# A change to a kernel

A Trainium2 kernel in Tile for eight cores. Each change is traced through the code before it is run; then its result is given, and at the end why.

## The inputs

From the reference program:

~~~python
kernel_name = 'mk_xattn_seq_d1_seqx_r4_c0a098'
~~~

The reference program's inputs, by name, type and shape, before any split over the cores:

~~~text
x: bfloat16 [2, 1024, 256]
ctx_768: bfloat16 [2, 154, 192]
L0_xattn_ln1_g: bfloat16 [256]
L0_xattn_ln1_b: bfloat16 [256]
L0_xattn_ln2_g: bfloat16 [256]
L0_xattn_ln2_b: bfloat16 [256]
L0_xattn_ln3_g: bfloat16 [256]
L0_xattn_ln3_b: bfloat16 [256]
L0_xattn_sa_wq: bfloat16 [256, 1024]
L0_xattn_sa_wk: bfloat16 [256, 1024]
L0_xattn_sa_wv: bfloat16 [256, 1024]
L0_xattn_sa_wo: bfloat16 [1024, 256]
L0_xattn_sa_bo: bfloat16 [256]
L0_xattn_ca_wq: bfloat16 [256, 1024]
L0_xattn_ca_wk: bfloat16 [192, 1024]
L0_xattn_ca_wv: bfloat16 [192, 1024]
L0_xattn_ca_wo: bfloat16 [1024, 256]
L0_xattn_ca_bo: bfloat16 [256]
L0_xattn_ff_w1: bfloat16 [256, 2048]
L0_xattn_ff_b1: bfloat16 [2048]
L0_xattn_ff_w2: bfloat16 [1024, 256]
L0_xattn_ff_b2: bfloat16 [256]
~~~

## The kernel

This version passes the check below.

~~~python
import contextlib
import functools
import concourse.bass as bass
from concourse import masks, mybir
from concourse.kernels.custom_comms.operand import DstId, remote_transfer
from concourse.libnrt import (
    TRN2_NUM_CORES_PER_NODE,
    PhysicalAddress,
    get_dma_mask_from_physical,
    logical_to_physical_core_id,
)
BF = mybir.dt.bfloat16
F32 = mybir.dt.float32
ACT = mybir.ActivationFunctionType
ALU = mybir.AluOpType
NODE = TRN2_NUM_CORES_PER_NODE
CHIP = [list(range(8))]
EPS = 1e-5
NH = 16
VW = 65
KW = 512
CW = KW + 2 * 4 * VW
XK = 2 * 154
XW = XK + 2 * 4 * VW
def input_shard_spec():
    return {
        "x": ("core_a", ("core_b", "hbm"), None),
        "ctx_768": ("core_a", None, None),
        "L0_xattn_ca_wk": (None, ("core_b", "hbm")),
        "L0_xattn_ca_wv": (None, ("core_b", "hbm")),
    }
@functools.cache
def phys_table(node):
    return tuple(logical_to_physical_core_id(lg, node, trn_type="TRN2") for lg in range(NODE))
@functools.cache
def routes(node, lg, targets):
    ps = phys_table(node)
    per = min(16, min(bin(get_dma_mask_from_physical(ps[lg], ps[t])).count("1") for t in targets)) // len(targets)
    taken, out = 0, []
    for t in targets:
        free = get_dma_mask_from_physical(ps[lg], ps[t]) & ~taken
        mine = [e for e in range(16) if free >> e & 1][:per]
        assert len(mine) == per
        m = sum(1 << e for e in mine)
        taken |= m
        out.append((t, m))
    return tuple(out)
def arms_n():
    return NODE if phys_table(0) == phys_table(1) else 4 * NODE
def send_to(node, lg, targets, src, dst_of):
    ps = phys_table(node)
    res = []
    for t, m in routes(node, lg, targets):
        pa = PhysicalAddress.from_phys(ps[t])
        dst, sem = dst_of(t)
        res.append(
            remote_transfer(
                dst_ids=[DstId(rid=pa.rid, pnc=pa.pnc)], dma_engine_mask=m, remote_sem=sem, src=src, dst=dst
            )
        )
    return res
def kernel(tc, ins, outs):
    nc = tc.nc
    I = {k.replace("L0_xattn_", ""): v for k, v in ins.items()}
    out = outs[0]
    SYNC = mybir.DependencyInfo(mybir.DependencyClass.Sync, mybir.DependencyReason.DATA)
    ENG = mybir.EngineType
    with (
        tc.sbuf_pool(name="const", bufs=1) as cp,
        tc.sbuf_pool(name="work", bufs=3) as wp,
        tc.psum_pool(name="psc", bufs=2) as pss,
        tc.psum_pool(name="psa", bufs=2) as psa,
        tc.psum_pool(name="psm", bufs=2) as psm,
        contextlib.ExitStack() as stack,
    ):
        x_sb = cp.tile([128, 2, 256], BF, name="x_sb")
        nc.sync.dma_start(out=x_sb[:], in_=I["x"].rearrange("o (t p) d -> p (o t) d", p=128))
        vec1 = cp.tile([4, 128], BF, name="vec1")
        for i, n in enumerate(("ln1_g", "ln1_b")):
            nc.scalar.dma_start(out=vec1[2 * i : 2 * i + 2, :], in_=I[n].rearrange("(a b) -> a b", b=128))
        wqkv = cp.tile([128, 3, 2, 1024], BF, name="wqkv")
        WQ = ("sa_wk", "sa_wq", "sa_wv")
        for lo, hi in ((0, 256), (256, 1024)):
            for j, n in enumerate(WQ):
                nc.sync.dma_start(out=wqkv[:, j, :, lo:hi], in_=I[n].rearrange("(k p) n -> p k n", p=128)[:, :, lo:hi])
        ctx_sb = cp.tile([77, 2, 192], BF, name="ctx_sb")
        cwk = cp.tile([96, 2, 256], BF, name="cwk")
        cwv = cp.tile([96, 2, 256], BF, name="cwv")
        nc.sync.dma_start(out=ctx_sb[:], in_=I["ctx_768"].rearrange("o (t p) d -> p (o t) d", p=77))
        nc.sync.dma_start(out=cwk[:], in_=I["ca_wk"].rearrange("(k p) n -> p k n", p=96))
        nc.sync.dma_start(out=cwv[:], in_=I["ca_wv"].rearrange("(k p) n -> p k n", p=96))
        vec2 = cp.tile([24, 128], BF, name="vec2")
        bo = cp.tile([128, 3, 256], BF, name="bo")
        wo = cp.tile([128, 8, 256], BF, name="wo")
        cwq = cp.tile([128, 2, 1024], BF, name="cwq")
        cwo = cp.tile([128, 8, 256], BF, name="cwo")
        w1 = cp.tile([128, 2, 2048], BF, name="w1")
        w2 = cp.tile([128, 8, 256], BF, name="w2")
        def late_loads(after):
            dmas = []
            for i, n in enumerate(("ln2_g", "ln2_b", "ln3_g", "ln3_b")):
                dmas.append((vec2[2 * i : 2 * i + 2, :], I[n].rearrange("(a b) -> a b", b=128)))
            dmas.append((vec2[8:24, :], I["ff_b1"].rearrange("(a b) -> a b", b=128)))
            for j, n in enumerate(("sa_bo", "ca_bo", "ff_b2")):
                dmas.append((bo[:, j], I[n][:].unsqueeze(0).to_broadcast([128, 256])))
            dmas += [
                (wo[:], I["sa_wo"].rearrange("(k p) n -> p k n", p=128)),
                (cwq[:], I["ca_wq"].rearrange("(k p) n -> p k n", p=128)),
                (cwo[:], I["ca_wo"].rearrange("(k p) n -> p k n", p=128)),
                (w1[:], I["ff_w1"].rearrange("(k p) n -> p k n", p=128)),
                (w2[:], I["ff_w2"].rearrange("(k p) n -> p k n", p=128)),
            ]
            for o, i in dmas:
                d = nc.sync.dma_start(out=o, in_=i)
                tc.add_manual_dep(d.ins, after.ins.name, SYNC, reason="after the exchange starts")
        warm = cp.tile([128, 512], BF, name="warm")
        nc.vector.memset(warm[:], 0.0)
        ident = cp.tile([128, 128], BF, name="ident")
        masks.make_identity(nc, ident[:])
        neghalf = cp.tile([128, 2], F32, name="neghalf")
        nc.gpsimd.memset(neghalf[:], -0.5)
        nc.scalar.preload_act_table(ACT.Exp)
        def ps1(shape, dt=F32):
            return psm.tile(shape, dt, tag="m", name="m")
        def heat(ap, n):
            for _ in range(n):
                nc.tensor.matmul(ap, lhsT=warm[:, 0:128], rhs=warm[:], start=True, stop=True, skip_group_check=True)
        def pacc():
            return psa.tile([128, 512], F32, tag="acc", name="acc")
        def psc():
            return pss.tile([128, 2, 512], F32, tag="sc", name="sc")
        vec1T = cp.tile([128, 4], F32, name="vec1T")
        vec2T = cp.tile([128, 24], F32, name="vec2T")
        def ln_stats(src, name):
            st = wp.tile([128, 6], F32, tag="st", name="st")
            nc.vector.bn_stats(out=st[:], in_=src)
            mv = wp.tile([128, 2], F32, tag="mv", name="mv")
            nc.vector.bn_aggr(out=mv[:], in_=st[:])
            ve = wp.tile([128, 1], F32, tag="ve", name="ve")
            nc.vector.tensor_scalar(out=ve[:], in0=mv[:, 1:2], scalar1=EPS, scalar2=None, op0=ALU.add)
            rs = wp.tile([128, 1], F32, tag="rs", name="rs")
            nc.gpsimd.tensor_tensor(out=rs[:], in0=ve[:], in1=neghalf[:, 0:1], op=ALU.pow)
            xh = wp.tile([128, 256], BF, tag="xh", name="xh")
            nc.vector.tensor_scalar(
                out=xh[:], in0=src, scalar1=mv[:, 0:1], scalar2=rs[:], op0=ALU.subtract, op1=ALU.mult
            )
            return xh
        def ln_stats2():
            mv = wp.tile([128, 2, 2], F32, tag="mv2", name="mv2")
            for t in range(2):
                st = wp.tile([128, 6], F32, tag="st", name="st")
                nc.vector.bn_stats(out=st[:], in_=x_sb[:, t])
                nc.vector.bn_aggr(out=mv[:, t], in_=st[:])
            ve = wp.tile([128, 2], F32, tag="ve2", name="ve2")
            nc.vector.tensor_scalar(out=ve[:], in0=mv[:, :, 1], scalar1=EPS, scalar2=None, op0=ALU.add)
            rs = wp.tile([128, 2], F32, tag="rs2", name="rs2")
            nc.gpsimd.tensor_tensor(out=rs[:], in0=ve[:], in1=neghalf[:], op=ALU.pow)
            res = []
            for t in range(2):
                xh = wp.tile([128, 256], BF, tag="xh", name="xh")
                nc.vector.tensor_scalar(out=xh[:], in0=x_sb[:, t], scalar1=mv[:, t, 0:1], scalar2=rs[:, t : t + 1],
                                        op0=ALU.subtract, op1=ALU.mult)
                res.append(xh)
            return res
        def ln_T(xh, g, b, hT, col, act=False):
            if act:
                tps = [ps1([128, 128], BF), psa.tile([128, 128], BF, tag="acc", name="acc")]
            else:
                tp = ps1([128, 2, 128], BF)
                tps = [tp[:, k] for k in range(2)]
            for k in range(2):
                nc.tensor.transpose(tps[k][:], xh[:, k * 128 : k * 128 + 128], ident[:])
            for k in range(2):
                o = hT[:, k, col : col + 128]
                if act and k:
                    nc.scalar.activation(out=o, in_=tps[k][:], func=ACT.Identity, scale=g[:, k : k + 1], bias=b[:, k : k + 1])
                else:
                    nc.vector.tensor_scalar(out=o, in0=tps[k][:], scalar1=g[:, k : k + 1], scalar2=b[:, k : k + 1],
                                            op0=ALU.mult, op1=ALU.add)
        qT = [cp.tile([128, 2, 256], BF, name=f"qT{c}") for c in range(4)]
        kv = [cp.tile([128, CW], BF, name=f"kv{c}") for c in range(4)]
        kvr = [[cp.tile([128, CW], BF, name=f"kvr{c}{i}") for i in range(3)] for c in range(4)]
        gath = [cp.tile([128, 7, 256], BF, name=f"gath{t}") for t in range(2)]
        hT = cp.tile([128, 2, 256], BF, name="hT")
        def kv_views(ap):
            kt = ap[:, 0:KW].rearrange("p (r n) -> p r n", r=2)
            va = ap[:, KW:CW].rearrange("p (t h e) -> p t h e", t=2, h=4)
            return kt, va
        for c in range(4):
            nc.gpsimd.memset(kv_views(kv[c])[1][:, :, :, 64:65], 1.0)
        kxo = cp.tile([128, XW], BF, name="kxo")
        kx = [cp.tile([128, XW], BF, name=f"kx{c}") for c in range(4)]
        def kx_views(ap):
            return (ap[:, 0:XK].rearrange("p (r n) -> p r n", r=2),
                    ap[0:77, XK:XW].rearrange("p (t h e) -> p t h e", t=2, h=4))
        def proj_k(c, j=0, dst=None, eng=None):
            kp = ps1([128, 2, 256]) if j == 0 else pacc()[:].rearrange("p (r n) -> p r n", r=2)
            for r in range(2):
                for k in range(2):
                    lo = c * 256 + r * 128
                    nc.tensor.matmul(kp[:, r], lhsT=wqkv[:, j, k, lo : lo + 128], rhs=hT[:, k],
                                     start=(k == 0), stop=(k == 1))
            if j == 0:
                nc.vector.tensor_copy(out=kv_views(kv[c])[0], in_=kp[:])
            elif c == 0:
                nc.scalar.copy(out=qT[c][:], in_=kp[:])
            else:
                nc.vector.tensor_copy(out=qT[c][:], in_=kp[:])
        def proj_v(c):
            va = kv_views(kv[c])[1]
            vp = ps1([128, 2, 256])
            for t in range(2):
                for k in range(2):
                    nc.tensor.matmul(vp[:, t], lhsT=hT[:, k, t * 128 : t * 128 + 128],
                                     rhs=wqkv[:, 2, k, c * 256 : c * 256 + 256], start=(k == 0), stop=(k == 1))
            src = vp[:].rearrange("p t (h e) -> p t h e", h=4)
            if c == 0:
                return nc.vector.tensor_copy(out=va[:, :, :, 0:64], in_=src)
            return nc.scalar.copy(out=va[:, :, :, 0:64], in_=src)
        ctxT = cp.tile([96, 2, 154], BF, name="ctxT")
        def f_vec2():
            vps = ps1([128, 24], BF)
            nc.tensor.transpose(vps[:], vec2[:], ident[0:24, 0:24])
            nc.vector.tensor_copy(out=vec2T[:], in_=vps[:])
        def f_ctxT():
            cps = ps1([96, 2, 2, 78], BF)
            for k in range(2):
                for t in range(2):
                    nc.tensor.transpose(cps[:, k, t, 0:77], ctx_sb[:, t, k * 96 : k * 96 + 96], ident[0:77, 0:77])
            nc.vector.tensor_copy(out=ctxT[:].rearrange("p k (t n) -> p k t n", t=2), in_=cps[:, :, :, 0:77])
        def f_k2():
            kp = ps1([128, 2, 154])
            for r in range(2):
                for k in range(2):
                    nc.tensor.matmul(kp[:, r], lhsT=cwk[:, k, r * 128 : r * 128 + 128],
                                     rhs=ctxT[:, k], start=(k == 0), stop=(k == 1))
            nc.vector.tensor_copy(out=kx_views(kxo)[0], in_=kp[:])
        def f_v2():
            vp = ps1([77, 2, 256])
            for t in range(2):
                for k in range(2):
                    nc.tensor.matmul(vp[:, t], lhsT=ctxT[:, k, t * 77 : t * 77 + 77], rhs=cwv[:, k],
                                     start=(k == 0), stop=(k == 1))
            nc.vector.tensor_copy(out=kx_views(kxo)[1][:, :, :, 0:64], in_=vp[:].rearrange("p t (h e) -> p t h e", h=4))
        class Chunk:
            def __init__(self, qsel, ksel, vsel, part, oT, c):
                self.q, self.k, self.v, self.part, self.oT, self.c = qsel, ksel, vsel, part, oT, c
                self.acc = None
                self.pts = {}
            def qk(self, u, items):
                n = len(items)
                part = self.part
                sc = psc()
                for s, (r, kt) in enumerate(items):
                    for hh in range(2):
                        lo = hh * 64
                        nc.tensor.matmul(sc[0:part, hh, s * 128 : s * 128 + 128],
                                         lhsT=self.k(r, kt)[lo : lo + 64], rhs=self.q(r)[lo : lo + 64],
                                         start=True, stop=True)
                pt = wp.tile([128, 2, 512], BF, tag="pt", name="pt", bufs=12)
                nc.scalar.activation(out=pt[0:part], in_=sc[0:part], func=ACT.Exp, scale=0.125)
                self.pts[u] = (pt, items)
            def pv(self, u, last=False):
                first = self.acc is None
                if first:
                    self.acc = pacc()
                pt, items = self.pts.pop(u)
                for s, (r, kt) in enumerate(items):
                    for hh in range(2):
                        idx = r * 2 + hh
                        nc.tensor.matmul(self.acc[:, idx * VW : idx * VW + VW],
                                         lhsT=pt[0 : self.part, hh, s * 128 : s * 128 + 128], rhs=self.v(r, kt, hh),
                                         start=first, stop=last and s >= len(items) - 2, skip_group_check=True)
                        first = False
            def norm(self):
                a = self.acc[:, 0 : 4 * VW].rearrange("p (h e) -> p h e", e=VW)
                rr = wp.tile([128, 4], F32, tag="r", name="r")
                nc.vector.reciprocal(out=rr[:], in_=a[:, :, 64])
                self.o = wp.tile([128, 256], BF, tag="o", name="o")
                nc.vector.tensor_tensor(
                    out=self.o[:].rearrange("p (h e) -> p h e", e=64), in0=a[:, :, 0:64],
                    in1=rr[:].unsqueeze(2).to_broadcast([128, 4, 64]), op=ALU.mult,
                )
            def trans(self):
                tp = ps1([128, 2, 128], BF)
                for j in range(2):
                    nc.tensor.transpose(tp[:, j], self.o[:, j * 128 : j * 128 + 128], ident[:])
                nc.vector.tensor_copy(out=self.oT[:, 2 * self.c : 2 * self.c + 2], in_=tp[:])
        def self_chunk(t, c, oT):
            def src(kt):
                return kv_views(kv[c][:] if kt < 2 else kvr[c][kt // 2 - 1][:])
            return Chunk(
                lambda r: qT[c][:, r, t * 128 : t * 128 + 128],
                lambda r, kt: src(kt)[0][:, r, (kt % 2) * 128 : (kt % 2) * 128 + 128],
                lambda r, kt, hh: src(kt)[1][:, kt % 2, r * 2 + hh],
                128, oT, c,
            )
        def cross_chunk(c, q2T, oT):
            return Chunk(
                lambda r: q2T[:, 2 * c + r],
                lambda r, kt: kx_views(kx[c])[0][:, r, kt * 77 : kt * 77 + 77],
                lambda r, kt, hh: kx_views(kx[c])[1][:, kt, 2 * r + hh],
                77, oT, c,
            )
        ops = {}
        def out_proj_a(key, oT, w, n=6):
            ops[key] = ps1([128, 256])
            for j in range(n):
                nc.tensor.matmul(ops[key][:], lhsT=oT[:, j], rhs=w[:, j], start=(j == 0), stop=False)
        def out_proj_b(key, oT, w, res, dst, n=6):
            ps = ops.pop(key)
            for j in range(n, 8):
                nc.tensor.matmul(ps[:], lhsT=oT[:, j], rhs=w[:, j], start=False, stop=(j == 7))
            nc.vector.tensor_tensor(out=dst, in0=ps[:], in1=res, op=ALU.add)
        def T(shape, dt, name):
            return [cp.tile(shape, dt, name=f"{name}{t}") for t in range(2)]
        xb, x1, x1b, x2, x2b = (T([128, 256], F32, n) for n in ("xb", "x1", "x1b", "x2", "x2b"))
        oT, oT2, q2T, fT = (T([128, 8, 128], BF, n) for n in ("oT", "oT2", "q2T", "fT"))
        h2T, h3T = (T([128, 2, 128], BF, n) for n in ("h2T", "h3T"))
        y = T([128, 256], BF, "y")
        ge = [[cp.tile([128, 512], F32, name=f"ge{t}{g}") for g in range(2)] for t in range(2)]
        def p_out1a(t):
            nc.gpsimd.tensor_tensor(out=xb[t][:], in0=x_sb[:, t], in1=bo[:, 0], op=ALU.add)
            out_proj_a((1, t), oT[t], wo)
        def p_out1b(t):
            out_proj_b((1, t), oT[t], wo, xb[t][:], x1[t][:])
        xh2, xh3 = {}, {}
        def p_ln2a(t):
            xh2[t] = ln_stats(x1[t][:], "2")
            nc.gpsimd.tensor_tensor(out=x1b[t][:], in0=x1[t][:], in1=bo[:, 1], op=ALU.add)
        def p_ln2b(t):
            ln_T(xh2[t], vec2T[:, 0:2], vec2T[:, 2:4], h2T[t], 0, act=t == 1)
        qps = {}
        def p_q2h(t, g, n):
            qps[t, g] = ps1([128, 4, 128])
            heat(qps[t, g][:].rearrange("p a b -> p (a b)"), n)
        def p_q2(t, g):
            qp = qps[t, g] if (t, g) in qps else ps1([128, 4, 128])
            for j in range(4):
                for k in range(2):
                    nc.tensor.matmul(qp[:, j], lhsT=cwq[:, k, (4 * g + j) * 128 : (4 * g + j) * 128 + 128],
                                     rhs=h2T[t][:, k], start=(k == 0), stop=(k == 1))
            if t:
                nc.scalar.copy(out=q2T[t][:, 4 * g : 4 * g + 4], in_=qp[:])
            else:
                nc.vector.tensor_copy(out=q2T[t][:, 4 * g : 4 * g + 4], in_=qp[:])
        def p_out2a(t):
            out_proj_a((2, t), oT2[t], cwo)
        def p_out2b(t):
            out_proj_b((2, t), oT2[t], cwo, x1b[t][:], x2[t][:])
        def p_ln3a(t):
            xh3[t] = ln_stats(x2[t][:], "3")
            nc.gpsimd.tensor_tensor(out=x2b[t][:], in0=x2[t][:], in1=bo[:, 2], op=ALU.add)
        def p_ln3b(t):
            ln_T(xh3[t], vec2T[:, 4:6], vec2T[:, 6:8], h3T[t], 0, act=t == 1)
        fps = {}
        def p_gate(t, g):
            ps = pacc()
            for j in range(4):
                m = 4 * g + j
                for k in range(2):
                    nc.tensor.matmul(ps[:, j * 128 : j * 128 + 128], lhsT=w1[:, k, 1024 + m * 128 : 1152 + m * 128],
                                     rhs=h3T[t][:, k], start=(k == 0), stop=(k == 1))
            for j in range(4):
                m = 4 * g + j
                nc.scalar.activation(out=ge[t][g][:, j * 128 : j * 128 + 128], in_=ps[:, j * 128 : j * 128 + 128],
                                     func=ACT.Gelu, bias=vec2T[:, 16 + m : 17 + m])
        def p_a(t, g):
            if t not in fps:
                fps[t] = psc()
            for j in range(4):
                m = 4 * g + j
                ps = fps[t][:, g, j * 128 : j * 128 + 128]
                for k in range(2):
                    nc.tensor.matmul(ps, lhsT=w1[:, k, m * 128 : m * 128 + 128], rhs=h3T[t][:, k],
                                     start=(k == 0), stop=(k == 1))
            for j in range(4):
                m = 4 * g + j
                nc.vector.scalar_tensor_tensor(out=fT[t][:, m], in0=fps[t][:, g, j * 128 : j * 128 + 128],
                                               scalar=vec2T[:, 8 + m : 9 + m], in1=ge[t][g][:, j * 128 : j * 128 + 128],
                                               op0=ALU.add, op1=ALU.mult)
        def p_ff2(t):
            ps = ps1([128, 256])
            for m in range(8):
                nc.tensor.matmul(ps[:], lhsT=fT[t][:, m], rhs=w2[:, m], start=(m == 0), stop=(m == 7))
            nc.vector.tensor_tensor(out=y[t][:], in0=ps[:], in1=x2b[t][:], op=ALU.add)
        LOC = [(r, kt) for kt in range(2) for r in range(2)]
        REM = [[(r, kt) for kt in (2 * i, 2 * i + 1) for r in range(2)] for i in (2, 1, 3)]
        S = {(t, c): self_chunk(t, c, oT[t]) for t in range(2) for c in range(4)}
        X = {(t, c): cross_chunk(c, q2T[t], oT2[t]) for t in range(2) for c in range(4)}
        cc = stack.enter_context(
            tc.collective(replica_groups=CHIP, shared_outs=[k[:] for k in sum(kvr, []) + kx + gath], sems=12)
        )
        CH = [(t, c) for t in range(2) for c in range(4)]
        order = tc.manual_schedule(engines={ENG.PE, ENG.Activation})
        with order:
            wps = psc()
            heat(wps[:, 0], 9)
            vps = ps1([128, 4], BF)
            nc.tensor.transpose(vps[:], vec1[:], ident[0:4, 0:4])
            nc.vector.tensor_copy(out=vec1T[:], in_=vps[:])
            xh = ln_stats2()
            nc.gpsimd.memset(kxo[:], 1.0)
            ln_T(xh[0], vec1T[:, 0:2], vec1T[:, 2:4], hT, 0, act=True)
            ln_T(xh[1], vec1T[:, 0:2], vec1T[:, 2:4], hT, 128, act=True)
            gate = None
            pend = []
            for c in range(4):
                for part in range(3):
                    if part == 0:
                        proj_k(c)
                    elif part == 1:
                        proj_k(c, 1)
                    else:
                        g = proj_v(c)
                        if c == 3:
                            gate = g
                        pend += [(0, c), (1, c)]
                    if part != 1 and (c or part == 2) and part != 2 and pend:
                        k = pend.pop(0)
                        S[k].qk(0, LOC)
                    elif part == 2 and c and pend:
                        k = pend.pop(0)
                        S[k].qk(0, LOC)
            f_ctxT()
            for k, f in zip(pend, (f_k2, f_v2)):
                S[k].qk(0, LOC)
                f()
            assert len(pend) == 2
            S[CH[0]].pv(0)
            S[CH[1]].pv(0)
        late_loads(gate)
        for arm in tc.SwitchCoreId([ENG.Pool], n=arms_n()):
            lg, node = arm.logical, arm.node_id_4 & 1
            me = lg % 4
            def own(c):
                if c < 4:
                    to = {lg ^ 1: (kvr[c][0][:], cc.sems[5 + c].sem), lg ^ 2: (kvr[c][1][:], cc.sems[c].sem)}
                else:
                    to = {t: (kx[me][:], cc.sems[9 if t != lg ^ 2 else 4].sem) for t in (lg, lg ^ 1, lg ^ 2)}
                cc.remote_dma_fused(send_to(node, lg, tuple(to), kv[c][:] if c < 4 else kxo[:], to.get))
            def forward(c):
                src = kvr[c][1] if c < 4 else kx[me ^ 2]
                dst = kvr[c][2] if c < 4 else src
                cc.wait_inc(cc.sems[c], 8 if c < 4 else 5, acquire=[src[:]])
                cc.remote_dma_fused(send_to(node, lg, (lg ^ 1,), src[:], lambda t: (dst[:], cc.sems[5 + c].sem)))
            for f, c in ((own, 0), (own, 1), (own, 2), (forward, 0), (own, 3), (forward, 1), (own, 4), (forward, 2),
                         (forward, 3), (forward, 4)):
                f(c)
        for c in range(4):
            cc.wait_inc(cc.sems[5 + c], 24, acquire=[kvr[c][0][:], kvr[c][2][:]])
        cc.wait_inc(cc.sems[9], 26, acquire=[k[:] for k in kx])
        fill1 = [None, lambda: p_out1a(0), lambda: p_out1b(0), lambda: p_ln2a(0), None, lambda: p_ln2b(0),
                 lambda: p_q2(0, 0), lambda: p_q2(0, 1)]
        fills = {(3, 2): [f_vec2], (4, 2): fill1}
        with tc.manual_schedule(engines={ENG.PE, ENG.Activation}):
            units = [(i, u) for i in range(8) for u in (1, 2, 3)]
            queue = []
            trans = []
            def finish_unit(i):
                n, u = units[i]
                ch = S[CH[n]]
                if u == 2 and 0 < n < 7:
                    S[CH[n + 1]].pv(0)
                ch.pv(u, last=(u == 3))
                if u == 3:
                    ch.norm()
                    trans.append((i + 1, ch))
                while trans and trans[0][0] <= i:
                    trans.pop(0)[1].trans()
            for i, (n, u) in enumerate(units):
                S[CH[n]].qk(u, REM[u - 1])
                queue += fills.pop((n, u), [])
                if i >= 2:
                    finish_unit(i - 2)
                if queue:
                    f = queue.pop(0)
                    if f:
                        f()
            assert not queue
            finish_unit(len(units) - 2)
            X[0, 0].qk(0, LOC)
            finish_unit(len(units) - 1)
            X[0, 1].qk(0, LOC)
            def cross_done(t, c):
                X[t, c].pv(0, last=True)
                X[t, c].norm()
            p_out1a(1)
            cross_done(0, 0)
            trans.pop(0)[1].trans()
            assert not trans
            X[0, 2].qk(0, LOC)
            p_out1b(1)
            p_ln2a(1)
            cross_done(0, 1)
            X[0, 0].trans()
            X[0, 3].qk(0, LOC)
            cross_done(0, 2)
            X[0, 1].trans()
            cross_done(0, 3)
            p_q2h(1, 0, 2)
            p_ln2b(1)
            p_q2(1, 0)
            X[0, 2].trans()
            X[1, 0].qk(0, LOC)
            p_q2(1, 1)
            X[0, 3].trans()
            X[1, 1].qk(0, LOC)
            p_out2a(0)
            p_out2b(0)
            p_ln3a(0)
            cross_done(1, 0)
            X[1, 2].qk(0, LOC)
            cross_done(1, 1)
            X[1, 0].trans()
            X[1, 3].qk(0, LOC)
            X[1, 1].trans()
            cross_done(1, 2)
            p_ln3b(0)
            X[1, 2].trans()
            p_out2a(1)
            cross_done(1, 3)
            p_gate(0, 0)
            X[1, 3].trans()
            p_out2b(1)
            p_ln3a(1)
            p_gate(0, 1)
            p_a(0, 0)
            p_a(0, 1)
            p_ln3b(1)
            p_gate(1, 0)
            p_gate(1, 1)
            p_ff2(0)
            p_a(1, 0)
            p_a(1, 1)
            p_ff2(1)
        for arm in tc.SwitchCoreId([ENG.Pool, ENG.SP], n=arms_n()):
            lg, node = arm.logical, arm.node_id_4 & 1
            r, root = lg % 8, lg - lg % 8
            if r:
                for t in range(2):
                    cc.remote_dma_fused(
                        send_to(node, lg, (root,), y[t][:], lambda _: (gath[t][:, r - 1], cc.sems[10 + t].sem))
                    )
            else:
                cc.wait_entry_barrier(synchronizes=[gath[t][:] for t in range(2)])
                for t in range(2):
                    cc.wait_inc(cc.sems[10 + t], 3 * 16 + 4 * 8, acquire=[gath[t][:]])
                for t in range(2):
                    o = out.rearrange("b (c t p) d -> t p (b c) d", t=2, p=128)[t]
                    nc.sync.dma_start(out=o[:, 0], in_=y[t][:])
                    nc.sync.dma_start(out=o[:, 1:8], in_=gath[t][:])
~~~

## The check

Each version is built for the chip and then run in the instruction-level simulator with its race detector on. The run must end, and the outputs must be finite and agree with the reference within bounds. A version can fail by a data race, a semaphore race, a deadlock, NaN or inf, wrong values, a read of memory that it has not written, or a refusal by the build. The simulator fills memory that was never written with NaN and refuses most reads of bytes that still belong to an earlier tile. Tile gives a tile its slot at its first write; tiles of one tag take their slots in the order in which the code first writes them, while other ready work may be reordered; a deadlock over slots is found when the kernel is built.

## Change 1, to the kernel above

~~~diff
--- before.py
+++ after.py
@@ -68,9 +68,9 @@
     with (
         tc.sbuf_pool(name="const", bufs=1) as cp,
         tc.sbuf_pool(name="work", bufs=3) as wp,
-        tc.psum_pool(name="psc", bufs=2) as pss,
-        tc.psum_pool(name="psa", bufs=2) as psa,
-        tc.psum_pool(name="psm", bufs=2) as psm,
+        tc.psum_pool(name="psc", bufs=3) as pss,
+        tc.psum_pool(name="psa", bufs=1) as psa,
+        tc.psum_pool(name="psm", bufs=1) as psm,
         contextlib.ExitStack() as stack,
     ):
         x_sb = cp.tile([128, 2, 256], BF, name="x_sb")
@@ -136,9 +136,9 @@
             nc.vector.bn_stats(out=st[:], in_=src)
             mv = wp.tile([128, 2], F32, tag="mv", name="mv")
             nc.vector.bn_aggr(out=mv[:], in_=st[:])
+            rs = wp.tile([128, 1], F32, tag="rs", name="rs")
             ve = wp.tile([128, 1], F32, tag="ve", name="ve")
             nc.vector.tensor_scalar(out=ve[:], in0=mv[:, 1:2], scalar1=EPS, scalar2=None, op0=ALU.add)
-            rs = wp.tile([128, 1], F32, tag="rs", name="rs")
             nc.gpsimd.tensor_tensor(out=rs[:], in0=ve[:], in1=neghalf[:, 0:1], op=ALU.pow)
             xh = wp.tile([128, 256], BF, tag="xh", name="xh")
             nc.vector.tensor_scalar(
@@ -151,9 +151,9 @@
                 st = wp.tile([128, 6], F32, tag="st", name="st")
                 nc.vector.bn_stats(out=st[:], in_=x_sb[:, t])
                 nc.vector.bn_aggr(out=mv[:, t], in_=st[:])
+            rs = wp.tile([128, 2], F32, tag="rs2", name="rs2")
             ve = wp.tile([128, 2], F32, tag="ve2", name="ve2")
             nc.vector.tensor_scalar(out=ve[:], in0=mv[:, :, 1], scalar1=EPS, scalar2=None, op0=ALU.add)
-            rs = wp.tile([128, 2], F32, tag="rs2", name="rs2")
             nc.gpsimd.tensor_tensor(out=rs[:], in0=ve[:], in1=neghalf[:], op=ALU.pow)
             res = []
             for t in range(2):
@@ -162,20 +162,20 @@
                                         op0=ALU.subtract, op1=ALU.mult)
                 res.append(xh)
             return res
-        def ln_T(xh, g, b, hT, col, act=False):
-            if act:
-                tps = [ps1([128, 128], BF), psa.tile([128, 128], BF, tag="acc", name="acc")]
+        def ln_T(xh, g, b, hT, col, pool=None, act=()):
+            if act == (1,):
+                tps = [ps1([128, 128], BF)[:], psa.tile([128, 128], BF, tag="acc", name="acc")[:]]
             else:
-                tp = ps1([128, 2, 128], BF)
+                tp = pool or ps1([128, 2, 128], BF)
                 tps = [tp[:, k] for k in range(2)]
             for k in range(2):
-                nc.tensor.transpose(tps[k][:], xh[:, k * 128 : k * 128 + 128], ident[:])
+                nc.tensor.transpose(tps[k], xh[:, k * 128 : k * 128 + 128], ident[:])
             for k in range(2):
                 o = hT[:, k, col : col + 128]
-                if act and k:
-                    nc.scalar.activation(out=o, in_=tps[k][:], func=ACT.Identity, scale=g[:, k : k + 1], bias=b[:, k : k + 1])
+                if k in act:
+                    nc.scalar.activation(out=o, in_=tps[k], func=ACT.Identity, scale=g[:, k : k + 1], bias=b[:, k : k + 1])
                 else:
-                    nc.vector.tensor_scalar(out=o, in0=tps[k][:], scalar1=g[:, k : k + 1], scalar2=b[:, k : k + 1],
+                    nc.vector.tensor_scalar(out=o, in0=tps[k], scalar1=g[:, k : k + 1], scalar2=b[:, k : k + 1],
                                             op0=ALU.mult, op1=ALU.add)
         qT = [cp.tile([128, 2, 256], BF, name=f"qT{c}") for c in range(4)]
         kv = [cp.tile([128, CW], BF, name=f"kv{c}") for c in range(4)]
@@ -208,12 +208,12 @@
                 nc.vector.tensor_copy(out=qT[c][:], in_=kp[:])
         def proj_v(c):
             va = kv_views(kv[c])[1]
-            vp = ps1([128, 2, 256])
+            vp = psc()[:, 0].rearrange("p (t n) -> p t n", t=2)
             for t in range(2):
                 for k in range(2):
                     nc.tensor.matmul(vp[:, t], lhsT=hT[:, k, t * 128 : t * 128 + 128],
                                      rhs=wqkv[:, 2, k, c * 256 : c * 256 + 256], start=(k == 0), stop=(k == 1))
-            src = vp[:].rearrange("p t (h e) -> p t h e", h=4)
+            src = vp.rearrange("p t (h e) -> p t h e", h=4)
             if c == 0:
                 return nc.vector.tensor_copy(out=va[:, :, :, 0:64], in_=src)
             return nc.scalar.copy(out=va[:, :, :, 0:64], in_=src)
@@ -304,14 +304,14 @@
             )
         ops = {}
         def out_proj_a(key, oT, w, n=6):
-            ops[key] = ps1([128, 256])
+            ops[key] = psc()[:, 0, 0:256] if key[1] else ps1([128, 256])[:]
             for j in range(n):
-                nc.tensor.matmul(ops[key][:], lhsT=oT[:, j], rhs=w[:, j], start=(j == 0), stop=False)
+                nc.tensor.matmul(ops[key], lhsT=oT[:, j], rhs=w[:, j], start=(j == 0), stop=False)
         def out_proj_b(key, oT, w, res, dst, n=6):
             ps = ops.pop(key)
             for j in range(n, 8):
-                nc.tensor.matmul(ps[:], lhsT=oT[:, j], rhs=w[:, j], start=False, stop=(j == 7))
-            nc.vector.tensor_tensor(out=dst, in0=ps[:], in1=res, op=ALU.add)
+                nc.tensor.matmul(ps, lhsT=oT[:, j], rhs=w[:, j], start=False, stop=(j == 7))
+            nc.vector.tensor_tensor(out=dst, in0=ps, in1=res, op=ALU.add)
         def T(shape, dt, name):
             return [cp.tile(shape, dt, name=f"{name}{t}") for t in range(2)]
         xb, x1, x1b, x2, x2b = (T([128, 256], F32, n) for n in ("xb", "x1", "x1b", "x2", "x2b"))
@@ -329,21 +329,23 @@
             xh2[t] = ln_stats(x1[t][:], "2")
             nc.gpsimd.tensor_tensor(out=x1b[t][:], in0=x1[t][:], in1=bo[:, 1], op=ALU.add)
         def p_ln2b(t):
-            ln_T(xh2[t], vec2T[:, 0:2], vec2T[:, 2:4], h2T[t], 0, act=t == 1)
-        qps = {}
-        def p_q2h(t, g, n):
-            qps[t, g] = ps1([128, 4, 128])
-            heat(qps[t, g][:].rearrange("p a b -> p (a b)"), n)
-        def p_q2(t, g):
-            qp = qps[t, g] if (t, g) in qps else ps1([128, 4, 128])
-            for j in range(4):
-                for k in range(2):
-                    nc.tensor.matmul(qp[:, j], lhsT=cwq[:, k, (4 * g + j) * 128 : (4 * g + j) * 128 + 128],
-                                     rhs=h2T[t][:, k], start=(k == 0), stop=(k == 1))
-            if t:
-                nc.scalar.copy(out=q2T[t][:, 4 * g : 4 * g + 4], in_=qp[:])
-            else:
-                nc.vector.tensor_copy(out=q2T[t][:, 4 * g : 4 * g + 4], in_=qp[:])
+            ln_T(xh2[t], vec2T[:, 0:2], vec2T[:, 2:4], h2T[t], 0, act=(1,) if t else ())
+        def p_q2(t, g, heats=0):
+            qp = psc()[:, 0] if t and g == 0 else ps1([128, 512])[:]
+            heat(qp, heats)
+            def mms():
+                for j in range(4):
+                    for k in range(2):
+                        nc.tensor.matmul(qp[:, j * 128 : j * 128 + 128],
+                                         lhsT=cwq[:, k, (4 * g + j) * 128 : (4 * g + j) * 128 + 128],
+                                         rhs=h2T[t][:, k], start=(k == 0), stop=(k == 1))
+                o = q2T[t][:, 4 * g : 4 * g + 4]
+                src = qp.rearrange("p (j n) -> p j n", j=4)
+                if t and g == 0:
+                    nc.scalar.copy(out=o, in_=src)
+                else:
+                    nc.vector.tensor_copy(out=o, in_=src)
+            return mms
         def p_out2a(t):
             out_proj_a((2, t), oT2[t], cwo)
         def p_out2b(t):
@@ -352,33 +354,43 @@
             xh3[t] = ln_stats(x2[t][:], "3")
             nc.gpsimd.tensor_tensor(out=x2b[t][:], in0=x2[t][:], in1=bo[:, 2], op=ALU.add)
         def p_ln3b(t):
-            ln_T(xh3[t], vec2T[:, 4:6], vec2T[:, 6:8], h3T[t], 0, act=t == 1)
+            ln_T(xh3[t], vec2T[:, 4:6], vec2T[:, 6:8], h3T[t], 0, act=(1,) if t else ())
         fps = {}
-        def p_gate(t, g):
-            ps = pacc()
-            for j in range(4):
-                m = 4 * g + j
-                for k in range(2):
-                    nc.tensor.matmul(ps[:, j * 128 : j * 128 + 128], lhsT=w1[:, k, 1024 + m * 128 : 1152 + m * 128],
-                                     rhs=h3T[t][:, k], start=(k == 0), stop=(k == 1))
-            for j in range(4):
-                m = 4 * g + j
-                nc.scalar.activation(out=ge[t][g][:, j * 128 : j * 128 + 128], in_=ps[:, j * 128 : j * 128 + 128],
-                                     func=ACT.Gelu, bias=vec2T[:, 16 + m : 17 + m])
-        def p_a(t, g):
-            if t not in fps:
-                fps[t] = psc()
-            for j in range(4):
-                m = 4 * g + j
-                ps = fps[t][:, g, j * 128 : j * 128 + 128]
-                for k in range(2):
-                    nc.tensor.matmul(ps, lhsT=w1[:, k, m * 128 : m * 128 + 128], rhs=h3T[t][:, k],
-                                     start=(k == 0), stop=(k == 1))
-            for j in range(4):
-                m = 4 * g + j
-                nc.vector.scalar_tensor_tensor(out=fT[t][:, m], in0=fps[t][:, g, j * 128 : j * 128 + 128],
-                                               scalar=vec2T[:, 8 + m : 9 + m], in1=ge[t][g][:, j * 128 : j * 128 + 128],
-                                               op0=ALU.add, op1=ALU.mult)
+        def p_gate(t, g, heats=0):
+            if t:
+                ps = psc()[:, 0]
+            else:
+                if (t, 1) not in fps:
+                    fps[t, 1] = psc()
+                ps = fps[t, 1][:, g]
+            heat(ps, heats)
+            def mms():
+                for j in range(4):
+                    m = 4 * g + j
+                    for k in range(2):
+                        nc.tensor.matmul(ps[:, j * 128 : j * 128 + 128], lhsT=w1[:, k, 1024 + m * 128 : 1152 + m * 128],
+                                         rhs=h3T[t][:, k], start=(k == 0), stop=(k == 1))
+            def gelu():
+                for j in range(4):
+                    m = 4 * g + j
+                    nc.scalar.activation(out=ge[t][g][:, j * 128 : j * 128 + 128], in_=ps[:, j * 128 : j * 128 + 128],
+                                         func=ACT.Gelu, bias=vec2T[:, 16 + m : 17 + m])
+            return mms, gelu
+        def p_a(t):
+            ps = psc()
+            for g in range(2):
+                for j in range(4):
+                    m = 4 * g + j
+                    for k in range(2):
+                        nc.tensor.matmul(ps[:, g, j * 128 : j * 128 + 128], lhsT=w1[:, k, m * 128 : m * 128 + 128],
+                                         rhs=h3T[t][:, k], start=(k == 0), stop=(k == 1))
+            def mul():
+                for m in range(8):
+                    g, j = divmod(m, 4)
+                    nc.vector.scalar_tensor_tensor(out=fT[t][:, m], in0=ps[:, g, j * 128 : j * 128 + 128],
+                                                   scalar=vec2T[:, 8 + m : 9 + m], in1=ge[t][g][:, j * 128 : j * 128 + 128],
+                                                   op0=ALU.add, op1=ALU.mult)
+            return mul
         def p_ff2(t):
             ps = ps1([128, 256])
             for m in range(8):
@@ -401,34 +413,24 @@
             nc.vector.tensor_copy(out=vec1T[:], in_=vps[:])
             xh = ln_stats2()
             nc.gpsimd.memset(kxo[:], 1.0)
-            ln_T(xh[0], vec1T[:, 0:2], vec1T[:, 2:4], hT, 0, act=True)
-            ln_T(xh[1], vec1T[:, 0:2], vec1T[:, 2:4], hT, 128, act=True)
-            gate = None
-            pend = []
+            ln_T(xh[0], vec1T[:, 0:2], vec1T[:, 2:4], hT, 0)
+            ln_T(xh[1], vec1T[:, 0:2], vec1T[:, 2:4], hT, 128, act=(0, 1),
+                 pool=psa.tile([128, 2, 128], BF, tag="acc", name="acc"))
+            def pair(c):
+                for t in range(2):
+                    S[t, c].qk(0, LOC)
             for c in range(4):
-                for part in range(3):
-                    if part == 0:
-                        proj_k(c)
-                    elif part == 1:
-                        proj_k(c, 1)
-                    else:
-                        g = proj_v(c)
-                        if c == 3:
-                            gate = g
-                        pend += [(0, c), (1, c)]
-                    if part != 1 and (c or part == 2) and part != 2 and pend:
-                        k = pend.pop(0)
-                        S[k].qk(0, LOC)
-                    elif part == 2 and c and pend:
-                        k = pend.pop(0)
-                        S[k].qk(0, LOC)
-            f_ctxT()
-            for k, f in zip(pend, (f_k2, f_v2)):
-                S[k].qk(0, LOC)
-                f()
-            assert len(pend) == 2
-            S[CH[0]].pv(0)
-            S[CH[1]].pv(0)
+                if c == 0:
+                    proj_k(0)
+                proj_k(c, 1)
+                gate = proj_v(c)
+                if c < 3:
+                    proj_k(c + 1)
+                else:
+                    f_ctxT()
+                    f_k2()
+                pair(c)
+            f_v2()
         late_loads(gate)
         for arm in tc.SwitchCoreId([ENG.Pool], n=arms_n()):
             lg, node = arm.logical, arm.node_id_4 & 1
@@ -450,90 +452,102 @@
         for c in range(4):
             cc.wait_inc(cc.sems[5 + c], 24, acquire=[kvr[c][0][:], kvr[c][2][:]])
         cc.wait_inc(cc.sems[9], 26, acquire=[k[:] for k in kx])
-        fill1 = [None, lambda: p_out1a(0), lambda: p_out1b(0), lambda: p_ln2a(0), None, lambda: p_ln2b(0),
-                 lambda: p_q2(0, 0), lambda: p_q2(0, 1)]
-        fills = {(3, 2): [f_vec2], (4, 2): fill1}
         with tc.manual_schedule(engines={ENG.PE, ENG.Activation}):
-            units = [(i, u) for i in range(8) for u in (1, 2, 3)]
-            queue = []
-            trans = []
-            def finish_unit(i):
-                n, u = units[i]
-                ch = S[CH[n]]
-                if u == 2 and 0 < n < 7:
-                    S[CH[n + 1]].pv(0)
-                ch.pv(u, last=(u == 3))
-                if u == 3:
-                    ch.norm()
-                    trans.append((i + 1, ch))
-                while trans and trans[0][0] <= i:
-                    trans.pop(0)[1].trans()
-            for i, (n, u) in enumerate(units):
-                S[CH[n]].qk(u, REM[u - 1])
-                queue += fills.pop((n, u), [])
-                if i >= 2:
-                    finish_unit(i - 2)
+            order = [(t, c) for t in (0, 1, "x") for c in range(4)]
+            chunk = {k: X[0, k[1]] if k[0] == "x" else S[k] for k in order}
+            units, pvs = [], []
+            for k in order:
+                us = (0,) if k[0] == "x" else (1, 2, 3)
+                if k[0] != "x":
+                    pvs.append((k, 0, len(units), False))
+                for u in us:
+                    pvs.append((k, u, len(units), u == us[-1]))
+                    units.append((k, u))
+            fills = {
+                (0, 2): [f_vec2],
+                (0, 3): [None, lambda: (p_out1a(0), p_out1b(0), p_ln2a(0)), None, lambda: p_ln2b(0),
+                         lambda: p_q2(0, 0)(), lambda: p_q2(0, 1)()],
+                (1, 3): [lambda: (p_out1b(1), p_ln2a(1))],
+            }
+            queue, trans = [], []
+            def batch(avail):
+                ready = trans[:]
+                trans.clear()
+                for ch, _ in ready:
+                    ch.trans()
+                while pvs and pvs[0][2] <= avail:
+                    k, u, _, last = pvs.pop(0)
+                    chunk[k].pv(u, last=last)
+                    if last:
+                        chunk[k].norm()
+                        trans.append((chunk[k], k))
+                        if k == (1, 3):
+                            p_out1a(1)
+                        break
+                for _, k in ready:
+                    queue.extend(fills.pop(k, []))
                 if queue:
                     f = queue.pop(0)
                     if f:
                         f()
-            assert not queue
-            finish_unit(len(units) - 2)
-            X[0, 0].qk(0, LOC)
-            finish_unit(len(units) - 1)
-            X[0, 1].qk(0, LOC)
-            def cross_done(t, c):
-                X[t, c].pv(0, last=True)
-                X[t, c].norm()
-            p_out1a(1)
-            cross_done(0, 0)
-            trans.pop(0)[1].trans()
+            for i in range(0, len(units), 2):
+                for k, u in units[i : i + 2]:
+                    chunk[k].qk(u, LOC if k[0] == "x" else REM[u - 1])
+                batch(i)
+                if len([p for p in pvs if p[2] <= i]) > 2:
+                    batch(i)
+            while pvs:
+                batch(len(units))
+            assert not fills and not queue, (fills, queue)
+            q20 = p_q2(1, 0, 2)
+            p_ln2b(1)
+            q20()
+            trans.pop(0)[0].trans()
             assert not trans
-            X[0, 2].qk(0, LOC)
-            p_out1b(1)
-            p_ln2a(1)
-            cross_done(0, 1)
-            X[0, 0].trans()
-            X[0, 3].qk(0, LOC)
-            cross_done(0, 2)
-            X[0, 1].trans()
-            cross_done(0, 3)
-            p_q2h(1, 0, 2)
-            p_ln2b(1)
-            p_q2(1, 0)
-            X[0, 2].trans()
+            p_q2(1, 1)()
+            def cross_done(c):
+                X[1, c].pv(0, last=True)
+                X[1, c].norm()
             X[1, 0].qk(0, LOC)
-            p_q2(1, 1)
-            X[0, 3].trans()
             X[1, 1].qk(0, LOC)
             p_out2a(0)
             p_out2b(0)
             p_ln3a(0)
-            cross_done(1, 0)
+            cross_done(0)
             X[1, 2].qk(0, LOC)
-            cross_done(1, 1)
             X[1, 0].trans()
+            cross_done(1)
             X[1, 3].qk(0, LOC)
+            nc.scalar.preload_act_table(ACT.Gelu)
             X[1, 1].trans()
-            cross_done(1, 2)
+            cross_done(2)
             p_ln3b(0)
             X[1, 2].trans()
             p_out2a(1)
-            cross_done(1, 3)
-            p_gate(0, 0)
+            cross_done(3)
+            gs = [p_gate(0, g) for g in range(2)]
+            gs[0][0]()
             X[1, 3].trans()
             p_out2b(1)
             p_ln3a(1)
-            p_gate(0, 1)
-            p_a(0, 0)
-            p_a(0, 1)
+            gs[1][0]()
+            gs[0][1]()
+            gs[1][1]()
+            mul = p_a(0)
+            mul()
+            g0 = p_gate(1, 0)
             p_ln3b(1)
-            p_gate(1, 0)
-            p_gate(1, 1)
+            g0[0]()
+            g0[1]()
+            g1 = p_gate(1, 1)
+            g1[0]()
+            g1[1]()
             p_ff2(0)
-            p_a(1, 0)
-            p_a(1, 1)
+            p_a(1)()
             p_ff2(1)
+        for t in range(2):
+            o = out.rearrange("b (c t p) d -> t p (b c) d", t=2, p=128)[t]
+            nc.scalar.dma_start(out=o[:, 0], in_=y[t][:])
         for arm in tc.SwitchCoreId([ENG.Pool, ENG.SP], n=arms_n()):
             lg, node = arm.logical, arm.node_id_4 & 1
             r, root = lg % 8, lg - lg % 8
@@ -548,5 +562,4 @@
                     cc.wait_inc(cc.sems[10 + t], 3 * 16 + 4 * 8, acquire=[gath[t][:]])
                 for t in range(2):
                     o = out.rearrange("b (c t p) d -> t p (b c) d", t=2, p=128)[t]
-                    nc.sync.dma_start(out=o[:, 0], in_=y[t][:])
                     nc.sync.dma_start(out=o[:, 1:8], in_=gath[t][:])
~~~

### Trace

1. The diff, hunk by hunk.
 - PSUM pools: `psc` 2→3 bufs, `psa` 2→1, `psm` 2→1.
 - `ln_stats` and `ln_stats2`: the `tile()` call of `rs` moves up.
 - `ln_T`: new `pool` and tuple `act`; `tps` now holds APs.
 - `proj_v`: its output moves from tag "m" to half of an "sc" tile.
 - `out_proj_a/b`: t=1 uses "sc", t=0 uses "m".
 - `p_q2`, `p_gate`, `p_a`: split into parts that are called apart, with a new tag for `p_gate` and `p_q2(1, 0)`.
 - First phase: reordered; its `pv(0)` calls leave.
 - Second phase: `units/pvs/fills/batch` replace `finish_unit`; the tail is reordered, and a Gelu table preload is added.
 - Output: `o[:, 0]` leaves the root arm and becomes `nc.scalar.dma_start` on every core.

2. PSUM space. An "sc" tile is [128,2,512] F32, 4 KiB, two banks. 3×2 + 1 + 1 = 8 banks of 2 KiB, exactly the eight that the Trainium skill's PSUM page gives. "m" and "acc" tiles are at most 512 F32, one bank. It fits with nothing left over.

3. `rs` moved above `ve`: a slot is taken at first write, and `ve` is still written first. Separate tags. Nothing changes.

4. `ln_T`. `xh[0]` uses one "m" tile; `xh[1]` uses one "acc" tile with `act=(0, 1)`, so both evacuations run on ScalarE with per-partition `scale` and `bias`, as one half did before. For `act=(1,)`, one "m" and one "acc" tile. Each transpose writes 128 bf16 elements, a unit-step even run from a 4-byte boundary, so each element lands in place. All of `hT` is written before `proj_k(0)`.

5. Can single-slot "acc" lock in the first phase? The order is the ln_T tile, then `pacc()` in `proj_k(c, 1)` four times, each evacuated at once to `qT[c]`. No chunk accumulator opens there, since `S[CH[0]].pv(0)` is gone. "m": `vec1T`, ln_T, `proj_k(0..3)`, `f_ctxT`, `f_k2`, `f_v2`, each evacuated at once. ScalarE's order (Identity, `qT0` copy, Exp, V copies) follows PE's, so no cycle appears. `pair(c)` follows the q, K and V of chunk c.

6. `batch` by hand. Chunk n has units 3n..3n+2 and pv entries at availability 3n, 3n, 3n+1, 3n+2; cross chunk c has unit 24+c.
 - i=0: qk 0,1; pv n0 u0,u1.
 - i=2: qk 2,3; n0 u2,u3, norm.
 - i=4: n0 trans; n1 u0,u1,u2.
 - i=6: n1 u3. Two entries remain ready, and 2 > 2 is false.
 - i=8: n2 whole. i=10: n2 trans; n3 u0..u2; `f_vec2`.
 - i=12: n3 u3. i=14: n3 trans; n4 whole; the six fills of (0,3) queue, None is popped.
 - i=16: n5 u0..u2; out1a, out1b, ln2a for t=0. i=18: None. i=20: n6 whole; `p_ln2b(0)`.
 - i=22: n6 trans; n7 u0..u2; `p_q2(0, 0)`.
 - i=24: qk X0,X1; n7 u3; `p_out1a(1)`; `p_q2(0, 1)`.
 - i=26: qk X2,X3; n7 trans; X0 pv; `p_out1b(1)`, `p_ln2a(1)`.
 - Then three drain batches for X1, X2, X3. `fills` and `queue` end empty, so the assert holds; X3's trans alone is left, as the later `pop` expects.

7. Does a cross qk read `q2T[0]` before it is written? X0 and X1 read indices 0..3, written by `p_q2(0, 0)` at i=22, before i=24. X2 and X3 read 4..7, written at i=24, before i=26. `p_ln2b(0)` at i=20 precedes both and follows `f_vec2` at i=10. In order, by one batch.

8. Does `oT` arrive in time? `p_out1a(1)` reads columns 0..5, whose last transpose is n6 at i=22. `p_out1b(1)` reads 6,7 after n7's trans in the same batch. `p_out1a(0)` at 16 follows n3's trans at 14. For t=0 cross, X3's trans precedes `p_out2a(0)`; for t=1, three transposes precede `p_out2a(1)` and the fourth precedes `p_out2b(1)`.

9. Does "pt" (12 slots) overflow? Eight are live on entry. Each i adds two: peaks are 10 at i=0, 2, 4, then 9 at i=6 and 10 at i=8, after which they fall to 7 or 8 and lower. Below 12.

10. "acc" with one slot: after `last`, `norm` is emitted and the loop breaks, so the next chunk opens only after its predecessor is read. `p_ln2b(1)` takes "acc" after X3's norm; `p_ln3b(1)` after `cross_done(3)`. In the tail each `cross_done` does pv then norm. The slot is always free in emitted order.

11. "m" with one slot: `p_out1a(0)` holds it only until the adjacent `p_out1b(0)`, likewise `p_out2a(0)`/`p_out2b(0)`. Trans calls do not fall between. The t=1 groups, which do span transposes, are in "sc".

12. "sc" with three slots: `p_out1a(1)` holds one across X2/X3 qk, which have two others. In the tail `p_out2a(1)` and the shared `fps[0, 1]` are live, then `p_a(0)` is the third; `g0` is first written after `p_out2b(1)` and the two gelus have been emitted, so slots return. No cycle.

13. Accumulation bits. A chunk's first matmul, u=0 always, has `start=first` and clears the whole bank; the other columns then overwrite, as the PSUM page describes. Split out-projection groups own their banks while open. `heat` precedes `q20`, whose `start=(k == 0)` overwrites. The two gates share an "sc" tile but lie in different banks.

14. FF order: both t=0 gelus precede `p_a(0)`'s `mul`; `g0`,`g1` precede `p_a(1)()`. Every `ge` and `fT` byte is written first. The table preload follows the last Exp, `X[1, 3].qk`; it touches no data.

15. Output. `o[:, 0]` from ScalarE and `o[:, 1:8]` from SP are disjoint, and `y[t]` is a tracked dependency. Do other cores harm slot 0? Only if `out` is one shared buffer. Previously non-root cores wrote no output and gathered to the root through SBUF, which suits per-core outputs with only the root's compared. The layout of `out` is not printed, so this remains the small doubt. Semaphore counts 24, 26, 3*16 + 4*8 and the sends are untouched.

16. Weighing: no order, slot or bank fault was found. The riskiest new access is X[0,2]'s read of `q2T[0]` indices 4..7, closed by `p_q2(0, 1)` in the i=24 batch; the unconditional write of `o[:, 0]` is the remaining uncertainty. The forecast is that it passes.

Verdict before the run: it passes the check (chance of passing: 82 in 100).

### Result

The version passed the check.

## Why change 1 passed

A near version read memory that it had not written, or went out of bounds:

~~~text
concourse.bass_interp.WorkerFailure: Worker process crashed during simulation: 1 (exit code 1), 2 (exit code 1), 3 (exit code 1), 4 (exit code 1)
Worker 1 raised RuntimeError: Attempt to read data for sbuf tensor q2T0_193 (id: 67) accessed memory that's uninitialized
(The other workers' errors are in this exception's `raised`, and on stderr.)
~~~

From that version to this one (the hunks that bear on the fault; 5 others are left out):

~~~diff
--- before.py
+++ after.py
@@ -454,5 +454,5 @@
         cc.wait_inc(cc.sems[9], 26, acquire=[k[:] for k in kx])
         with tc.manual_schedule(engines={ENG.PE, ENG.Activation}):
-            order = [(0, c) for c in range(4)] + [(1, c) for c in range(3)] + [("x", c) for c in range(4)] + [(1, 3)]
+            order = [(t, c) for t in (0, 1, "x") for c in range(4)]
             chunk = {k: X[0, k[1]] if k[0] == "x" else S[k] for k in order}
             units, pvs = [], []
@@ -466,7 +466,7 @@
             fills = {
                 (0, 2): [f_vec2],
-                (0, 3): [None, lambda: p_out1a(0), lambda: (p_out1b(0), p_ln2a(0)), None, lambda: p_ln2b(0),
+                (0, 3): [None, lambda: (p_out1a(0), p_out1b(0), p_ln2a(0)), None, lambda: p_ln2b(0),
                          lambda: p_q2(0, 0)(), lambda: p_q2(0, 1)()],
-                ("x", 3): [None, lambda: p_out2a(0), lambda: (p_out2b(0), p_ln3a(0))],
+                (1, 3): [lambda: (p_out1b(1), p_ln2a(1))],
             }
             queue, trans = [], []
~~~

The easiest place to break was the cross-attention of tile 0: `X[0, c].qk` reads `q2T[0]`, which only `p_q2(0, 0)` and `p_q2(0, 1)` write. Those run from a queue that gives up one entry per `batch`, after that trip's two `qk` calls.

Here `order = [(t, c) for t in (0, 1, "x") for c in range(4)]` puts X0 and X1 at units 24 and 25. The fills of (0, 3) enter at i=14; the merged `(p_out1a(0), p_out1b(0), p_ln2a(0))` keeps the list at six, so the two p_q2 calls come at i=22 and i=24, before the `qk` of i=24 and i=26.

The near version put the cross chunks before (1, 3), so X0 was unit 21, issued at i=20, and its seven-entry list gave `p_q2(0, 0)` only at i=24. The message fits: "sbuf tensor q2T0_193" uninitialized. Both lines count: with the new order but seven entries, i=24 would still issue X0 before that trip's p_q2 (not run). The rule, a read must follow the write in the emitted order, comes from the code and the message.

On a chip. No chip run of this version is shown, and a pass in the simulator leaves that open.

The trace in hindsight. The forecast was right. Step 7, on the counts of step 6, decided it; its trips recount correctly, from the fills entering at i=14 to the leftover X3 transpose. Step 16 is false in "X[0,2]'s read of `q2T[0]` indices 4..7": `q2T[:, 2 * c + r]` gives X[0,2] indices 4 and 5, and X[0,3] reads 6 and 7. The line it cites still covers both. Of the other steps' counts, the "pt" peaks of 10 and the eight PSUM banks hold. Step 15 rested on the unprinted layout of `out`; the pass settles that doubt for the checker.

To carry over. When work is moved into a queue that gives up one entry per loop trip, count the trip at which each entry runs and compare it with the trip that first reads its output, including whether the read is emitted before the queue is served in that trip.
